# A change to a kernel

A Trainium2 kernel in raw Bass. Each change is traced through the code before it is run; then its result is given, and at the end why.

## The inputs

From the reference program:

~~~python
kernel_name = 'mk_flamingo_gated_d2_seqx_r8_4b49d9'
~~~

The reference program's inputs, by name, type and shape:

~~~text
x: float32 [8, 128, 128]
ctx_1024: float32 [8, 128, 128]
g_xattn: float32 [2]
g_ffn: float32 [2]
L0_xattn_wq: float32 [128, 128]
L0_xattn_bq: float32 [128]
L0_xattn_wk: float32 [128, 128]
L0_xattn_bk: float32 [128]
L0_xattn_wv: float32 [128, 128]
L0_xattn_bv: float32 [128]
L0_xattn_wo: float32 [128, 128]
L0_xattn_bo: float32 [128]
L0_ffn_Wg: float32 [16, 128]
L0_ffn_W1: float32 [16, 128, 128]
L0_ffn_b1: float32 [16, 128]
L0_ffn_W2: float32 [16, 128, 128]
L0_ffn_b2: float32 [16, 128]
L0_ffn_W3: float32 [16, 128, 128]
L0_ffn_b3: float32 [16, 128]
L1_xattn_Wq: float32 [128, 128]
L1_xattn_bq: float32 [128]
L1_xattn_Wk: float32 [128, 128]
L1_xattn_bk: float32 [128]
L1_xattn_Wv: float32 [128, 128]
L1_xattn_bv: float32 [128]
L1_ffn_weight: float32 [128, 128]
L1_ffn_aux_weight1: float32 [128, 128]
L1_ffn_aux_weight2: float32 [128, 128]
L1_ffn_bias: float32 [128]
~~~

## The kernel

This version passes the check below. Parts that the changes do not touch are left out, as marked.

~~~python
import numpy as np
import concourse.bass as bass
from concourse import mybir
from contextlib import ExitStack
F32 = mybir.dt.float32
F32R = mybir.dt.float32r
BF16 = mybir.dt.bfloat16
F16 = mybir.dt.float16
U32 = mybir.dt.uint32
ALU = mybir.AluOpType
ACT = mybir.ActivationFunctionType
AX = mybir.AxisListType.X
P = 128
D = 128
B = 8
HALVES = 2
HB = B // HALVES
HT = HB * P
T = B * P
H = 16
HD = D // H
# ... lines 22 to 30 left out
(W_V, W_O, W_Q1, W_K1, W_F, W_A1, W_A2, W_G, W_LOW) = (0, 256, 384, 512, 640, 768, 896, 1024, 1024 + E)
# ... lines 32 to 34 left out
MAX_ROW = HD * len(Q_PARTS)
TWO_ONES = 0x3F803F80
GROUPS = 4
GH = H // GROUPS
# ... lines 39 to 41 left out
VC = 3 * HD + 1
RING = 4
SETS = (range(0, HB), range(HB, HB + 2), range(HB + 2, B))
# ... lines 45 to 52 left out
def flamingo(nc, x, ctx_t, w_a, w_b, rows, gates, b2, w_big, b_cols, out):
    scale0 = float(HD) ** -0.5
    scale1 = float(D) ** -0.5
    web_dram = nc.dram_tensor("web_dram", [E, T], F32, kind="Internal").ap()
    stack = ExitStack()
    with stack:
        def sb(name, shape, dt=F32):
            return stack.enter_context(nc.sbuf_tensor(name, shape, dt))
        def sem(name):
            return stack.enter_context(nc.semaphore(name))
        def set_seqs(k):
            return slice(SETS[k].start, SETS[k].stop)
        def set_tok(k):
            return slice(SETS[k].start * P, SETS[k].stop * P)
        def set_cols(k):
            return slice(0, len(SETS[k]) * P)
        def norm_range(norm, k):
            return seqs_range(k) if norm <= 2 else SETS[k]
        def flat(ap):
            return ap.rearrange("p b t -> p (b t)")
        x0 = sb("x0", [P, B, D])
        x1 = sb("x1", [P, B, D])
        x2 = x0
        x3 = x1
        xn = sb("xn", [P, B, D])
        xn_t = sb("xn_t", [P, T])
        xh = sb("xh", [P, T], F32R)
        xl = sb("xl", [P, T], F32R)
# ... lines 81 to 87 stand in the diff
        b2_twice = sb("b2_twice", [E, D])
        wh = sb("wh", [P, E, 3 * D], F32R)
        wl = sb("wl", [P, E, 3 * D], F32R)
        bcol = sb("bcol", [P, E, 3])
        stats = sb("stats", [P, B, 6])
        mv = sb("mv", [P, B, 2])
        var_eps = sb("var_eps", [P, B])
        rstd = sb("rstd", [P, B])
        minus_half = sb("minus_half", [P, B])
        identb = sb("identb", [P, P], BF16)
        rest = x1[:, :, :].rearrange("p b d -> p (b d)").rearrange("p (s t) -> p s t", s=2)
# ... lines 99 to 105 stand in the diff
        negm_rows = sb("negm_rows", [2 * H, 2, P], BF16)
        o_sum = sb("o_sum", [P, 2, D])
        o_nat = sb("o_nat", [P, 2, D])
        o_t = sb("o_t", [P, 2, P])
        den = sb("den", [P, 2, H])
        wf = sb("wf", [P, 2, D])
        raw = sb("raw", [P, B, E])
# ... lines 113 to 122 left out
        wt_t = sb("wt_t", [E, T])
        with ExitStack() as first:
# ... lines 125 to 127 left out
            pe_free = flat(pe[:, :, :]).bitcast(BF16)
            parts = [once(f"parts{n}", [P, 3, HT], BF16) for n in range(2)]
            parts += [pe_free[:, n * 3 * HT:(n + 1) * 3 * HT].rearrange("p (s t) -> p s t", s=3) for n in range(2)]
            p1 = once("p1", [P, RING, GH * P], F16)
            p2 = once("p2", [P, RING, GH * P], F16)
        hh = sb("hh", [P, HRING, HT], F32R)
        hl = sb("hl", [P, HRING, HT], F32R)
        qs_free = qs[:, :, :].rearrange("p h t -> p (h t)").bitcast(F32)
# ... lines 136 to 143 stand in the diff
        den1 = sb("den1", [P, 2, B])
        ps = stack.enter_context(nc.psum_tensor("ps", [P, 8, 512], F32))
        ident = wa[:, A_ID:A_ID + P]
        x_in, ctx_in = ([sem(f"{n}_in{h}") for h in range(HALVES)] for n in ("x", "ctx"))
        wa_in, wb_in, row_in, gate_in, b2_in, bcol_in = (
            sem(n) for n in ("wa_in", "wb_in", "row_in", "gate_in", "b2_in", "bcol_in"))
        rows_in = [sem(f"rows_in{n}") for n in range(4)]
        negm_in = [sem(f"negm_in{n}") for n in range(2)]
        web_in = [sem(f"web_in{n}") for n in range(WEB)]
        raw_in = [sem(f"raw_in{n}") for n in range(len(CHUNKS))]
        wt_out = sem("wt_out")
        out_done = sem("out_done")
        vec = sem("vec")
        vec_u = sem("vec_u")
        pads, pools_ready = sem("pads"), sem("pools_ready")
        var_ready, rstd_ready, xn_ready, xn_tr, xn_t_ready = (
            sem(n) for n in ("var_ready", "rstd_ready", "xn_ready", "xn_tr", "xn_t_ready"))
        proj_ready, part1, rest_ready, part2, part3 = (
# ... lines 162 to 169 stand in the diff
        st_ready, exp_done, p2_pool, p2_vec, av_done = (
            sem(n) for n in ("st_ready", "exp_done", "p2_pool", "p2_vec", "av_done"))
        o_done, o_proj, x1_done = (sem(n) for n in ("o_done", "o_proj", "x1_done"))
        x_split, gate_mm, gate_evac, gate_exp, wts_ready, wts_tr, wt_evac, b2_ready, b2_mm, low_done = (
            sem(n) for n in ("x_split", "gate_mm", "gate_evac", "gate_exp", "wts_ready", "wts_tr", "wt_evac",
                             "b2_ready", "b2_mm", "low_done"))
        a_ready, c_ready, act_t, h0_done, mult_done, hi_done, w2_done = (
# ... lines 177 to 185 stand in the diff
        def tok(b):
            return slice(b * P, (b + 1) * P)
        def half(h):
            return slice(h * HT, (h + 1) * HT)
        def seqs(h):
            return slice(h * HB, (h + 1) * HB)
        def seqs_range(h):
            return range(h * HB, (h + 1) * HB)
# ... lines 194 to 212 left out
        def stage_bank(stage, k):
            n = ("experts", "norm 3", "queries", "scores", "probabilities", "values", "norm 4", "last").index(stage)
            return (6, 0, 2)[k] + n % 2
        def norm_bank(norm, h):
            return 4 + h if norm == 1 else (0, 6)[h] if norm == 2 else stage_bank(f"norm {norm}", h)
# ... lines 218 to 221 left out
        block = stack.enter_context(nc.Block())
        @block.sync
        def _(sp):
            x_t = x.rearrange("b t d -> t b d")
            sp.dma_start(x0[:, seqs(0), :], x_t[:, seqs(0), :]).then_inc(x_in[0], 16)
            sp.dma_start(wa[:, :], w_a).then_inc(wa_in, 16)
            sp.dma_start(x0[:, seqs(1), :], x_t[:, seqs(1), :]).then_inc(x_in[1], 16)
# ... lines 229 to 235 stand in the diff
                sp.wait_ge(pads, n + 1)
                for part, ready in enumerate((part1, part2, part3)):
                    sp.wait_ge(ready, n + 1)
                    for r, term in enumerate(terms):
                        if term == part:
                            sp.dma_start(dst[r * HD:(r + 1) * HD, :, half(n // 2)],
                                         parts[n][:, part, :]).then_inc(rows_in[n], 16)
            sp.dma_start(b2_sb[:, :], b2).then_inc(b2_in, 16)
            sp.dma_start(bcol[:, :, 1:3], b_cols).then_inc(bcol_in, 16)
            def bring_weights(c):
                lo, hi = CHUNKS[c]
                dst = w_first if c == 0 else w_rest[:, lo - EARLY:hi - EARLY, :]
                sp.dma_start(dst, w_big[:, lo:hi, :]).then_inc(raw_in[c], 16)
            sp.wait_ge(v_proj, 4)
            sp.wait_ge(k1_proj, 2)
            bring_weights(0)
            for b in range(B):
                sp.wait_ge(t_evac, t_before_negm(b) + 1)
                sp.dma_start(qs[MAX_ROW:MAX_ROW + 2, :, tok(b)], negm_rows[:, b % 2, :]).then_inc(negm_in[b % 2], 16)
            def store_weights(h):
                sp.wait_ge(wt_evac, h + 1)
                sp.dma_start(web_dram[:, half(h)], wt_t[:, half(h)]).then_inc(wt_out, 16)
                sp.wait_ge(wt_out, 16 * (h + 1))
            def spread(u, e, s, h):
                wait(sp, mult_done, u - (WEB - 1))
                sp.dma_start(web[:, s, :], web_dram[bass.ds(e, 1), half(h)].partition_broadcast(P))\
                    .then_inc(web_in[s], 16)
            sp.wait_ge(st_ready, NG)
# ... lines 264 to 269 left out
            with sp.Fori(WEB, E - WEB + 1, WEB) as e:
# ... lines 271 to 273 left out
            with sp.Fori(0, E - WEB + 1, WEB) as e:
# ... lines 275 to 277 left out
            for k in range(len(SETS)):
                sp.wait_ge(x4_done, k + 1)
                sp.dma_start(out_t[:, set_seqs(k), :], x4[:, set_seqs(k), :]).then_inc(out_done, 16)
            sp.wait_ge(out_done, 16 * len(SETS))
        @block.gpsimd
        def _(pool):
            def root(norm, k):
                bs = norm_range(norm, k)
                pool.wait_ge(var_ready, norm_count(norm, k))
# ... lines 287 to 294 stand in the diff
            pool.memset(ks[:, :, HT:T].bitcast(U32), TWO_ONES).then_inc(pads, 1)
            pool.memset(qs[:, :, HT:T].bitcast(U32), 0).then_inc(pads, 1)
# ... lines 297 to 303 stand in the diff
                pool.tensor_tensor(v_parts[:, hv, 0:HD], vf, v_parts[:, hv, HD:2 * HD], ALU.subtract).then_inc(v_done, 1)
            def split13(e):
                pool.wait_ge(w_hi, e + 1)
                pool.tensor_tensor(wl[:, bass.ds(e, 1), 0:2 * D], w_of(e)[:, :, 0:2 * D],
                                   wh[:, bass.ds(e, 1), 0:2 * D].bitcast(F32), ALU.subtract).then_inc(w13_lo, 1)
            for j in range(NG):
# ... lines 310 to 318 left out
            def weight(u, s, w):
# ... lines 320 to 323 left out
                pool.tensor_tensor(hw[:, w, :], h0[:, s, :], web[:, w, :], ALU.mult).then_inc(mult_done, 1)
# ... lines 325 to 333 left out
                weight(u, u % 2, u % WEB)
                if u == 1:
                    root(2, 1)
                if u == E + 5:
                    root(3, 0)
            for norm, k in NORMS[NORMS.index((4, 0)):]:
# ... lines 340 to 345 stand in the diff
                act.wait_ge(proj_ready, n + 1)
                act.activation(parts[n][:, 0, :], ps[:, n, :], ACT.Identity, bias=wa[:, col:col + 1]).then_inc(part1, 1)
            def second_part(n):
                act.wait_ge(rest_ready, n + 1)
                act.activation(parts[n][:, 1, :], rest[:, n % 2, :], ACT.Copy).then_inc(part2, 1)
            for h in range(HALVES):
                first_part(2 * h)
                act.wait_ge(xn_tr, h + 1)
                act.activation(xn_t[:, half(h)], ps[:, 4 + h, :], ACT.Copy).then_inc(xn_t_ready, 1)
                second_part(2 * h)
                first_part(2 * h + 1)
                second_part(2 * h + 1)
# ... lines 358 to 378 stand in the diff
            act.activation(b2_twice[:, :], b2_sb[:, :], ACT.Copy, scale=2.0).then_inc(b2_ready, 1)
            def norm_out(norm, k):
                bs = norm_range(norm, k)
                columns, src = slice(bs.start * P, bs.stop * P), ps[:, norm_bank(norm, k), 0:len(bs) * P]
                act.wait_ge(xn_tr, norm_count(norm, k))
                if norm == 2:
                    act.activation(xh[:, columns], src, ACT.Copy)
                act.activation(xn_t[:, columns], src, ACT.Copy).then_inc(xn_t_ready, 1)
            def gate_exponential(h):
                act.wait_ge(gate_evac, h + 1)
                act.activation(sg[:, seqs(h), :], raw[:, seqs(h), :], ACT.Exp, scale=-1.0).then_inc(gate_exp, 1)
            def high_w(e):
                if isinstance(e, int):
                    act.wait_ge(raw_in[[e < hi for lo, hi in CHUNKS].index(True)], 16)
                act.activation(wh[:, bass.ds(e, 1), :], w_of(e), ACT.Copy).then_inc(w_hi, 1)
            def high_h(u):
# ... lines 395 to 397 left out
                act.activation(hh[:, w, :], hw[:, w, :], ACT.Copy).then_inc(hi_done, 1)
            def first_product(u, e, s):
                act.wait_ge(a_ready, u + 1)
                wait(act, h0_done, u - 1)
                act.activation(a1[:, s, :], ps[:, s, :], ACT.Identity,
                               bias=bcol[:, bass.ds(e, 1), 1:2].rearrange("p e o -> p (e o)"))
# ... lines 404 to 409 stand in the diff
                    gate_exponential(0)
                if step in (STEP_EXP - 6, STEP_EXP - 4):
                    high_w(0 if step == STEP_EXP - 6 else 1)
                j = step - ST_LAG
                if j == 0:
                    act.wait_ge(rows_in[2], 16 * len(K_PARTS))
                    act.wait_ge(rows_in[3], 16 * len(Q_PARTS))
                if 0 <= j < NG:
                    act.wait_ge(st_ready, j + 1)
                    wait_p2(act, j - RING)
                    act.activation(pe[:, j % RING, :], ps[:, 2 + j % 2, :], ACT.Exp, scale=scale0)
                    wait(act, av_done, j - RING + 1)
                    act.activation(p1[:, j % RING, :], ps[:, 2 + j % 2, :], ACT.Exp, scale=scale0).then_inc(exp_done, 1)
                if step % GROUPS == 1:
                    b = step // GROUPS - 1
                    if 0 <= b < B:
# ... lines 426 to 428 left out
                        act.activation(negm_rows[:, b % 2, :], ps[0:2 * H, 6, 0:P // 2].bitcast(BF16),
                                       ACT.Copy).then_inc(t_evac, 1)
                    b = step // GROUPS - 4
                    if 0 <= b < B:
                        act.wait_ge(t_ready, t_before_o(b) + 1)
                        wait(act, o_proj, b - 1)
                        act.activation(o_t[:, b % 2, :], ps[:, 6, 0:P], ACT.Copy).then_inc(t_evac, 1)
# ... lines 436 to 439 left out
            def y_out(k):
                h, first = divmod(SETS[k].start, HB)
                act.wait_ge(w2_done, E * (h + 1))
                act.activation(y_t[:, set_tok(k)], ps[:, 4 + h, first * P:(first + len(SETS[k])) * P],
                               ACT.Copy).then_inc(y_evac, 1)
            def queries(k):
                act.wait_ge(q1_mm, k + 1)
                act.activation(q1_t[:, set_tok(k)], ps[:, stage_bank("queries", k), set_cols(k)], ACT.Identity,
                               bias=wa[:, A_COL + 2:A_COL + 3]).then_inc(q1_evac, 1)
            def exponentials(k):
                act.wait_ge(negm1_done, k + 1)
                for i, b in enumerate(SETS[k]):
                    e = act.activation(pr[:, b, :], ps[:, stage_bank("scores", k), tok(i)], ACT.Exp, scale=scale1,
# ... lines 453 to 460 stand in the diff
                if u >= 3:
                    high_h(u - 3)
                first_product(u, u % E, u % 2)
                if u == 4:
                    norm_out(2, 1)
                if u == 7:
# ... lines 467 to 477 left out
            late = (1, 2)
            for k in late:
                y_out(k)
            norm_out(4, 0)
            for k in late:
                norm_out(3, k)
            for k in late:
                queries(k)
            last_tanh(0)
            for k in late:
                exponentials(k)
            for k in late:
                norm_out(4, k)
            for k in late:
                last_tanh(k)
        @block.tensor
        def _(pe_):
# ... lines 495 to 497 left out
            def gate_scores(h):
                pe_.wait_ge(xn_t_ready, norm_count(2, h))
                for i in range(HB):
                    m = pe_.matmul(ps[:, gate_bank(h), i * E:(i + 1) * E], xn_t[:, tok(h * HB + i)],
                                   wb[:, W_G:W_G + E], start=True, stop=True)
                m.then_inc(gate_mm, 1)
            def turn_weights(h):
                pe_.wait_ge(wts_ready, h + 1)
                pe_.wait_ge(low_done, h + 1)
                for i in range(HB):
                    t = pe_.transpose(ps[0:E, wts_bank(h), tok(i)], wts[:, h * HB + i, :], ident)
                t.then_inc(wts_tr, 1)
            def turn_sequences(bs, bank):
                for i, b in enumerate(bs):
                    t = pe_.transpose(ps[:, bank, tok(i)], xn[:, b, :], ident)
                t.then_inc(xn_tr, 1)
            pe_.wait_ge(wa_in, 16)
            for h in range(HALVES):
                pe_.wait_ge(ctx_in[h], 16)
                pe_.matmul(ps[:, 2 * h, :], wa[:, A_WK:A_WK + D], ctx_sb[:, half(h)], start=True,
                           stop=True).then_inc(proj_ready, 1)
                pe_.wait_ge(xn_ready, h + 1)
                turn_sequences(seqs_range(h), 4 + h)
# ... lines 521 to 541 stand in the diff
                for bank, col, freed, ready in ((u % 2, 0, act_t, a_ready), (2 + u % 2, D, h0_done, c_ready)):
                    wait(pe_, freed, u - 1)
                    cols = slice(col, col + D)
                    pe_.matmul(ps[:, bank, :], wh[:, e, cols], xh[:, half(h)], start=True, stop=False)
                    pe_.matmul(ps[:, bank, :], wh[:, e, cols], xl[:, half(h)], start=False, stop=False)
# ... lines 547 to 552 stand in the diff
                if step == STEP_N2 + 3:
                    gate_scores(0)
                if step == STEP_N2 + 8:
                    turn_weights(0)
                j = step
                if j < NG:
                    b, g = divmod(j, GROUPS)
                    if j % (GROUPS * HB) == 0:
                        for n in (0, 1):
                            pe_.wait_ge(rows_in[2 * (b // HB) + n], 16 * len(Q_PARTS))
# ... lines 563 to 565 left out
                    for i in range(GH):
                        m = pe_.matmul(ps[:, j % 2, tok(i)], qs[:, g * GH + i, tok(b)], ks[:, g * GH + i, tok(b)],
# ... lines 568 to 572 left out
                if 0 <= j < NG:
# ... lines 574 to 577 left out
                    for i in range(GH):
                        m = pe_.matmul(ps[:, 2 + j % 2, tok(i)], ks[:, g * GH + i, tok(b)], qs[:, g * GH + i, tok(b)],
# ... lines 580 to 582 left out
                if 0 <= j < NG:
                    b, g = divmod(j, GROUPS)
                    if j == 0:
                        pe_.wait_ge(k1_evac, 2)
                    if j % (GROUPS * HB) == 0:
                        pe_.wait_ge(v_done, b // HB + 1)
# ... lines 589 to 591 left out
                    for i in range(GH):
                        hd = g * GH + i
                        pe_.matmul(ps[:, 4 + b % 2, hd * VC:(hd + 1) * VC], p1[:, j % RING, tok(i)],
                                   v_parts[:, b * H + hd, :], start=True, stop=True)
                        m = pe_.matmul(ps[:, 4 + b % 2, hd * VC + HD:(hd + 1) * VC], p2[:, j % RING, tok(i)],
                                       v_parts[:, b * H + hd, HD:VC], start=False, stop=True, skip_group_check=True)
                    m.then_inc(av_done, 1)
                if step % GROUPS == 1:
                    b = step // GROUPS - 1
# ... lines 601 to 606 stand in the diff
                                      identb[:, :]).then_inc(t_ready, 1)
                    b = step // GROUPS - 4
                    if 0 <= b < B:
                        pe_.wait_ge(o_done, b + 1)
                        wait(pe_, t_evac, t_before_o(b))
                        pe_.transpose(ps[:, 6, 0:P], o_nat[:, b % 2, :], ident).then_inc(t_ready, 1)
                if step % GROUPS == 2:
                    b = step // GROUPS - 4
                    if 0 <= b < B:
                        pe_.wait_ge(t_evac, t_before_o(b) + 1)
# ... lines 617 to 623 stand in the diff
                        pe_.wait_ge(low_done, 1)
                        pe_.wait_ge(wt_evac, 1)
                        pe_.wait_ge(exp_done, NG)
                    up((step - STEP_EXP) // 2)
            def down(u):
                h, e = divmod(u, E)
                pe_.wait_ge(lo_done[u % 2], u + 2 - u % 2)
                wait(pe_, w2_lo, min(u, E - 1) + 1)
                y = ps[:, 4 + h, :]
                cols = slice(2 * D, 3 * D)
# ... lines 634 to 637 left out
            def open_sum(h):
                pe_.wait_ge(wt_evac, h + 1)
                pe_.matmul(ps[:, 4 + h, :], b2_twice[:, :], wt_t[:, half(h)], start=True, stop=True).then_inc(b2_mm, 1)
            def y_back(k):
                pe_.wait_ge(y_evac, k + 1)
                for i, b in enumerate(SETS[k]):
                    t = pe_.transpose(ps[:, stage_bank("experts", k), tok(i)], y_t[:, tok(b)], ident)
                t.then_inc(y_tr, 1)
            def queries(k):
                pe_.wait_ge(xn_t_ready, norm_count(3, k))
                pe_.matmul(ps[:, stage_bank("queries", k), set_cols(k)], wb[:, W_Q1:W_Q1 + D], xn_t[:, set_tok(k)],
                           start=True, stop=True).then_inc(q1_mm, 1)
            def scores(k):
                pe_.wait_ge(q1_evac, k + 1)
                for i, b in enumerate(SETS[k]):
                    m = pe_.matmul(ps[:, stage_bank("scores", k), tok(i)], q1_t[:, tok(b)], k1_t[:, tok(b)],
                                   start=True, stop=True)
                m.then_inc(s1_mm, 1)
            def turn_probabilities(k):
                pe_.wait_ge(p_done, k + 1)
                for i, b in enumerate(SETS[k]):
                    t = pe_.transpose(ps[:, stage_bank("probabilities", k), tok(i)], pr[:, b, :], ident)
                t.then_inc(p_tr, 1)
            def by_values(k):
                pe_.wait_ge(p_evac, k + 1)
                for i, b in enumerate(SETS[k]):
                    m = pe_.matmul(ps[:, stage_bank("values", k), tok(i)], pr_t[:, b, :], v1[:, b, :],
                                   start=True, stop=True)
                m.then_inc(av1_mm, 1)
# ... lines 667 to 674 stand in the diff
            open_sum(0)
            for u in range(EARLY, 2 * E):
                if u == E:
                    pe_.wait_ge(low_done, 2)
                up(u)
                if u >= HRING:
                    down(u - HRING)
# ... lines 682 to 703 left out
            late = (1, 2)
            for k in late:
                y_back(k)
            norm_turn(4, 0)
            for k in late:
                norm_turn(3, k)
            for k in late:
                queries(k)
            last_product(0)
            for k in late:
                scores(k)
            for k in late:
                turn_probabilities(k)
            for k in late:
                by_values(k)
            for k in late:
                norm_turn(4, k)
            for k in late:
                last_product(k)
        @block.vector
        def _(dve):
# ... lines 725 to 729 left out
            def statistics(src, bs):
                for b in bs:
                    s = dve.bn_stats(stats[:, b, :], src[:, b, :])
                link(s)
                for b in bs:
                    s = dve.bn_aggr(mv[:, b, :], stats[:, b, :])
                link(s)
                dve.tensor_scalar(var_eps[:, bs.start:bs.stop], mv[:, bs.start:bs.stop, 1:2]
                                  .rearrange("p b o -> p (b o)"), EPS, None, ALU.add).then_inc(var_ready, 1)
            def scaled(src, bs):
                for b in bs:
                    s = dve.tensor_scalar(xn[:, b, :], src[:, b, :], mv[:, b, 0:1], rstd[:, b:b + 1], ALU.subtract,
                                          ALU.mult)
# ... lines 743 to 746 left out
            def norm_low(h):
                dve.wait_ge(xn_t_ready, norm_count(2, h))
                dve.tensor_tensor(xl[:, half(h)], ps[:, norm_bank(2, h), :], xh[:, half(h)].bitcast(F32),
                                  ALU.subtract).then_inc(low_done, 1)
            def gate_out(h):
                dve.wait_ge(gate_mm, h + 1)
                dve.tensor_copy(raw[:, seqs(h), :], ps[:, gate_bank(h), 0:HB * E].rearrange("p (b e) -> p b e", b=HB))\
                    .then_inc(gate_evac, 1)
            def compare_groups(h):
                r, g = raw[:, seqs(h), :], gmax[:, seqs(h), :]
                dve.memset(cand[:, seqs(h), 0:4], BIG)
# ... lines 758 to 760 left out
                mine = g.unsqueeze(3).broadcast_to([P, HB, G, G])
                other = g.unsqueeze(2).broadcast_to([P, HB, G, G])
                dve.tensor_tensor(cmp_a[:, seqs(h)], other, mine, ALU.is_gt)
                link(dve.tensor_tensor(cmp_b[:, seqs(h)], other, mine, ALU.is_ge))
            def rank_groups(h):
                above, level, place = cmp_a[:, seqs(h)], cmp_b[:, seqs(h)], rank[:, seqs(h), :]
                before = wb[:, W_LOW:W_LOW + G * G].rearrange("p (g o) -> p g o", g=G).unsqueeze(1)\
                    .broadcast_to([P, HB, G, G])
                link(dve.tensor_tensor(level, level, before, ALU.mult))
                link(dve.tensor_tensor(above, above, level, ALU.max))
                link(dve.tensor_reduce(place, above, AX, ALU.add))
            def candidates(h):
                r, place = raw[:, seqs(h), :], rank[:, seqs(h), :]
                link(dve.tensor_scalar(place, place, 2.0, -BIG, ALU.is_ge, ALU.mult))
                link(dve.tensor_tensor(cand[:, seqs(h), 4:4 + E].rearrange("p b (g e) -> p b g e", g=G),
                                       r.rearrange("p b (g e) -> p b g e", g=G),
                                       place.unsqueeze(3).broadcast_to([P, HB, G, EG]), ALU.add))
# ... lines 778 to 784 left out
            def sigmoids(h):
                sig = sg[:, seqs(h)]
                dve.wait_ge(gate_exp, h + 1)
                link(dve.tensor_scalar(sig, sig, 1.0, None, ALU.add))
                link(dve.reciprocal(sig, sig))
            def share(h):
                sig, chosen, w, total = (t[:, seqs(h)] for t in (sg, left, wts, wsum))
                link(dve.scalar_tensor_tensor(w, chosen[:, :, 4:4 + E], (BIG + TAKEN) / 2, sig, ALU.is_ge, ALU.mult))
                link(dve.tensor_reduce(total, w, AX, ALU.add))
                link(dve.reciprocal(total, total))
                link(dve.tensor_scalar(total, total, ROUTE_SCALE / 2, None, ALU.mult))
                dve.tensor_tensor(w, w, total.unsqueeze(2).broadcast_to([P, HB, E]), ALU.mult).then_inc(wts_ready, 1)
            def weights_out(h):
                dve.wait_ge(wts_tr, h + 1)
                dve.tensor_copy(wt_t[:, half(h)], ps[0:E, wts_bank(h), :]).then_inc(wt_evac, 1)
# ... lines 800 to 804 left out
            def product(u):
                e, s = u % E, u % 2
                dve.wait_ge(act_t, u + 1)
                dve.scalar_tensor_tensor(uu[:, s, :], th[:, s, :], 1.0, a1[:, s, :], ALU.add,
                                         ALU.mult).then_inc(vec_u, 1)
# ... lines 810 to 814 left out
                dve.scalar_tensor_tensor(h0[:, s, :], ps[:, 2 + s, :], bcol[:, e, 2:3], uu[:, s, :], ALU.add,
                                         ALU.mult).then_inc(h0_done, 1)
# ... lines 817 to 820 left out
            for h in range(HALVES):
                dve.wait_ge(x_in[h], 16)
                statistics(x0, seqs_range(h))
            for h in range(HALVES):
                normalise(1, h, x0)
            for n in range(4):
                col = A_COL + (1 - n % 2)
                dve.wait_ge(part1, n + 1)
                wait(dve, part2, n - 1)
                r = rest[:, n % 2, :]
                dve.scalar_tensor_tensor(r, ps[:, n, :], wa[:, col:col + 1], parts[n][:, 0, :], ALU.add,
# ... lines 832 to 851 stand in the diff
                    statistics(x1, seqs_range(0))
                if step == STEP_N2 + 1:
                    normalise(2, 0, x1)
                if step == STEP_N2 + 3:
                    norm_low(0)
                if step == STEP_N2 + 4:
# ... lines 858 to 873 left out
                if j < NG:
# ... lines 875 to 880 left out
                    if g == GROUPS - 1:
                        dve.wait_ge(max_done, j + 1)
                        wait(dve, t_ready, t_before_negm(b - 2) + 1 if b >= 2 else 0)
                        link(dve.tensor_copy(negm_parts[:, b % 2, 0:H], negm[:, b % 2, :]))
                        dve.tensor_tensor(negm_parts[:, b % 2, H:2 * H], negm[:, b % 2, :], negm_parts[:, b % 2, 0:H],
# ... lines 886 to 892 left out
                if step % GROUPS == 0:
                    b = step // GROUPS - 4
                    if 0 <= b < B:
                        dve.wait_ge(av_done, GROUPS * (b + 1))
                        wait(dve, t_ready, t_before_o(b - 2) + 1 if b >= 2 else 0)
                        o = ps[:, 4 + b % 2, 0:H * VC].rearrange("p (h v) -> p h v", h=H)
                        dve.tensor_reduce(o_sum[:, b % 2, :].rearrange("p (h d) -> p h d", h=H),
                                          o[:, :, 0:3 * HD].rearrange("p h (t d) -> p h d t", t=3), AX, ALU.add)
                        link(dve.reciprocal(den[:, b % 2, :], o[:, :, 3 * HD:VC].rearrange("p h v -> p (h v)")))
                        dve.tensor_tensor(o_nat[:, b % 2, :].rearrange("p (h d) -> p h d", h=H),
                                          o_sum[:, b % 2, :].rearrange("p (h d) -> p h d", h=H),
                                          den[:, b % 2, :].unsqueeze(2).broadcast_to([P, H, HD]),
                                          ALU.mult).then_inc(o_done, 1)
                if step % GROUPS == 3:
# ... lines 907 to 913 stand in the diff
                dve.wait_ge(y_tr, k + 1)
                link(dve.scalar_tensor_tensor(flat(x2[:, set_seqs(k), :]), ps[:, stage_bank("experts", k), set_cols(k)],
                                              tg[:, 2:3], flat(x1[:, set_seqs(k), :]), ALU.mult, ALU.add))
                statistics(x2, SETS[k])
            def maxima(k):
                dve.wait_ge(s1_mm, k + 1)
                link(dve.tensor_reduce(negm1[:, 0, set_seqs(k)],
                                       ps[:, stage_bank("scores", k), set_cols(k)].rearrange("p (b k) -> p b k", k=P),
                                       AX, ALU.max, negate=True))
                dve.tensor_scalar(negm1[:, 1, set_seqs(k)], negm1[:, 0, set_seqs(k)], scale1, None,
                                  ALU.mult).then_inc(negm1_done, 1)
            def probabilities_out(k):
                dve.wait_ge(p_tr, k + 1)
                dve.tensor_copy(flat(pr_t[:, set_seqs(k), :]),
                                ps[:, stage_bank("probabilities", k), set_cols(k)]).then_inc(p_evac, 1)
                link(dve.reciprocal(den1[:, 1, set_seqs(k)], den1[:, 0, set_seqs(k)]))
                link(dve.tensor_scalar(den1[:, 1, set_seqs(k)], den1[:, 1, set_seqs(k)], tg[:, 1:2], None, ALU.mult))
            def after_attention(k):
                dve.wait_ge(av1_mm, k + 1)
                for i, b in enumerate(SETS[k]):
                    m = dve.scalar_tensor_tensor(x3[:, b, :], ps[:, stage_bank("values", k), tok(i)],
# ... lines 935 to 946 stand in the diff
                                         x3[:, set_seqs(k), :], ALU.mult, ALU.add).then_inc(x4_done, 1)
            dve.wait_ge(x1_done, B)
            statistics(x1, seqs_range(1))
            for u in range(EARLY, 2 * E):
                if u >= 3 and u % 2:
                    low_h(u - 3)
# ... lines 953 to 980 left out
            low_h(2 * E - 2)
            low_h(2 * E - 1)
            after_attention(0)
            late = (1, 2)
            after_experts(1)
            normalise(4, 0, x3)
# ... lines 987 to 993 stand in the diff
            for k in late:
                probabilities_out(k)
            for k in late:
# ... lines 997 to 1004 stand in the diff
    import concourse.bacc as bacc
    from concourse.bass_utils import run_bass_kernel_spmd
    v = {name: np.asarray(a) for name, a in inputs.items()}
    def by_depth(a):
        return a.reshape(H, HD, -1).transpose(1, 0, 2).reshape(D, -1)
    low = np.tril(np.ones((G, G), np.float32), -1).reshape(1, G * G)
    arrays = {
        "x": v["x"],
        "ctx_t": v["ctx_1024"].reshape(T, D).T,
        "w_a": np.concatenate([
            by_depth(v["L0_xattn_wk"]).T, by_depth(v["L0_xattn_wq"]).T, np.eye(P, dtype=np.float32),
            by_depth(v["L0_xattn_bq"]), by_depth(v["L0_xattn_bk"]),
            v["L1_xattn_bq"][:, None], v["L1_xattn_bk"][:, None]], axis=1),
        "w_b": np.concatenate([
            v["L0_xattn_wv"].T, v["L1_xattn_Wv"], v["L0_xattn_wo"].T, v["L1_xattn_Wq"], v["L1_xattn_Wk"],
            v["L1_ffn_weight"].T, v["L1_ffn_aux_weight1"].T, v["L1_ffn_aux_weight2"], v["L0_ffn_Wg"].T,
            np.repeat(low, P, axis=0)], axis=1),
        "rows": np.concatenate([v["L0_xattn_bo"], v["L0_xattn_bv"], v["L1_xattn_bv"], v["L1_ffn_bias"]])[None],
# ... lines 1023 to 1025 left out
        "b_cols": np.stack([v["L0_ffn_b1"].T, v["L0_ffn_b3"].T], axis=2),
# ... lines 1027 to 1036 left out
~~~

## The check

Each version is built for the chip and then run in the instruction-level simulator with its race detector on. The run must end, and the outputs must be finite and agree with the reference within bounds. A version can fail by a data race, a semaphore race, a deadlock, NaN or inf, wrong values, a read of memory that it has not written, or a refusal by the build. The simulator fills memory that was never written with NaN and refuses most reads of bytes that still belong to an earlier tile.

## Change 1, to the kernel above

~~~diff
--- before.py
+++ after.py
@@ -81,7 +81,8 @@
         ctx_sb = sb("ctx_sb", [P, T])
         wa = sb("wa", [P, A_W])
         wb = sb("wb", [P, B_W])
-        row_sb = sb("row_sb", [P, 4 * D])
+        row_sb = sb("row_sb", [1, 4 * D])
+        ones_row = sb("ones_row", [1, P])
         gate_sb = sb("gate_sb", [P, 4])
         tg = sb("tg", [P, 4])
         b2_sb = sb("b2_sb", [E, D])
@@ -99,7 +100,8 @@
         qs = sb("qs", [P, H, T], BF16)
         ks = sb("ks", [P, H, T], BF16)
         v_parts = sb("v_parts", [P, B * H, VC], BF16)
-        v1 = sb("v1", [P, B, D])
+        values = sb("values", [P, 2, B, D])
+        v0_flat, v1 = flat(values[:, 0, :, :]), values[:, 1, :, :]
         k1_t = sb("k1_t", [P, T])
         negm = sb("negm", [P, 2, H])
         negm_parts = sb("negm_parts", [P, 2, 2 * H], BF16)
@@ -136,8 +138,8 @@
         a1, th, uu, h0 = (qs_free[:, n * T:(n + 1) * T].rearrange("p (s t) -> p s t", s=2) for n in range(4))
         web, hw = (qs_free[:, n * T:(n + 2) * T].rearrange("p (s t) -> p s t", s=4) for n in (4, 6))
         ks_free = ks[:, :, :].rearrange("p h t -> p (h t)").bitcast(F32)
-        y_t, q1_t, pr, pr_t, ff, fft, x4 = (ks_free[:, n * T:(n + 1) * T] for n in range(7))
-        pr, pr_t, ff, fft, x4 = (t.rearrange("p (b t) -> p b t", b=B) for t in (pr, pr_t, ff, fft, x4))
+        y_t, q1_t, pr, pr_t, fft, x4 = (ks_free[:, n * T:(n + 1) * T] for n in range(6))
+        pr, pr_t, fft, x4 = (t.rearrange("p (b t) -> p b t", b=B) for t in (pr, pr_t, fft, x4))
         w_first = ctx_sb[:, 0:EARLY * 3 * D].rearrange("p (e w) -> p e w", e=EARLY)
         w_rest = ks_free[:, 0:(E - EARLY) * 3 * D].rearrange("p (e w) -> p e w", e=E - EARLY)
         negm1 = sb("negm1", [P, 2, B])
@@ -162,8 +164,8 @@
             sem(n) for n in ("proj_ready", "part1", "rest_ready", "part2", "part3"))
         v_proj, v_evac, v_part1, v_rest, v_part2, v_done = (
             sem(n) for n in ("v_proj", "v_evac", "v_part1", "v_rest", "v_part2", "v_done"))
-        k1_proj, k1_evac, wf_mm, wf_evac, tg_ready, identb_ready, xb_ready, bcol_ready = (
-            sem(n) for n in ("k1_proj", "k1_evac", "wf_mm", "wf_evac", "tg_ready", "identb_ready", "xb_ready",
+        k1_proj, k1_evac, wf_mm, wf_evac, tg_ready, identb_ready, bcol_ready = (
+            sem(n) for n in ("k1_proj", "k1_evac", "wf_mm", "wf_evac", "tg_ready", "identb_ready",
                              "bcol_ready"))
         s_ready, max_done, negm_ready, t_ready, t_evac = (
             sem(n) for n in ("s_ready", "max_done", "negm_ready", "t_ready", "t_evac"))
@@ -177,9 +179,9 @@
             sem(n) for n in ("a_ready", "c_ready", "act_t", "h0_done", "mult_done", "hi_done", "w2_done"))
         lo_done = [sem(f"lo_done{n}") for n in range(2)]
         w_hi, w13_lo, w2_lo = (sem(n) for n in ("w_hi", "w13_lo", "w2_lo"))
-        y_evac, y_tr, q1_mm, q1_evac, s1_mm, negm1_done, p_done, p_tr, p_evac, av1_mm, f_mm, f_add, f_tanh, x4_done = (
+        y_evac, y_tr, q1_mm, q1_evac, s1_mm, negm1_done, p_done, p_tr, p_evac, av1_mm, f_mm, f_tanh, x4_done = (
             sem(n) for n in ("y_evac", "y_tr", "q1_mm", "q1_evac", "s1_mm", "negm1_done", "p_done", "p_tr", "p_evac",
-                             "av1_mm", "f_mm", "f_add", "f_tanh", "x4_done"))
+                             "av1_mm", "f_mm", "f_tanh", "x4_done"))
         def wait(eng, s, count):
             if not isinstance(count, int) or count > 0:
                 eng.wait_ge(s, count)
@@ -229,7 +231,7 @@
             for h in range(HALVES):
                 sp.dma_start(ctx_sb[:, half(h)], ctx_t[:, half(h)]).then_inc(ctx_in[h], 16)
             sp.dma_start(wb[:, :], w_b).then_inc(wb_in, 16)
-            sp.dma_start(row_sb[:, :], rows.partition_broadcast(P)).then_inc(row_in, 16)
+            sp.dma_start(row_sb[:, :], rows).then_inc(row_in, 16)
             sp.dma_start(gate_sb[:, :], gates.partition_broadcast(P)).then_inc(gate_in, 16)
             for n in range(4):
                 dst, terms = (qs, Q_PARTS) if n % 2 else (ks, K_PARTS)
@@ -287,8 +289,9 @@
                 pool.tensor_tensor(rstd[:, bs.start:bs.stop], var_eps[:, bs.start:bs.stop],
                                    minus_half[:, bs.start:bs.stop], ALU.pow).then_inc(rstd_ready, 1)
             pool.memset(minus_half[:, :], -0.5).then_inc(pools_ready, 1)
+            pool.memset(ones_row[:, :], 1.0).then_inc(pools_ready, 1)
             pool.memset(ks[:, :, 0:HT].bitcast(U32), TWO_ONES).then_inc(pads, 1)
-            pool.wait_ge(pools_ready, 1)
+            pool.wait_ge(pools_ready, 2)
             for h in range(HALVES):
                 root(1, h)
             pool.memset(qs[:, :, 0:HT].bitcast(U32), 0).then_inc(pads, 1)
@@ -297,7 +300,7 @@
             pool.memset(v_parts[:, :, VC - 1:VC], 1.0).then_inc(pools_ready, 1)
             for h in range(HALVES):
                 hv = slice(h * HB * H, (h + 1) * HB * H)
-                vf = flat(xn[:, seqs(h), :]).rearrange("p (n d) -> p n d", d=HD)
+                vf = v0_flat[:, half(h)].rearrange("p (n d) -> p n d", d=HD)
                 pool.wait_ge(v_part1, h + 1)
                 pool.tensor_tensor(vf, vf, v_parts[:, hv, 2 * HD:3 * HD], ALU.subtract).then_inc(v_rest, 1)
                 pool.wait_ge(v_part2, h + 1)
@@ -340,6 +343,8 @@
                 root(norm, k)
         @block.scalar
         def _(act):
+            act.wait_ge(pools_ready, 1)
+            act.activation(stats[:, 0, 0:1], minus_half[:, 0:1], ACT.Exp)
             act.wait_ge(wa_in, 16)
             def first_part(n):
                 col = A_COL + (1 - n % 2)
@@ -358,21 +363,28 @@
             act.activation(identb[:, :], ident, ACT.Copy).then_inc(identb_ready, 1)
             act.wait_ge(gate_in, 16)
             act.activation(tg[:, :], gate_sb[:, :], ACT.Tanh).then_inc(tg_ready, 1)
+            def values_out(n):
+                act.wait_ge(v_proj, n + 1)
+                act.activation(values[:, :, 2 * n:2 * n + 2, :],
+                               ps[:, 6 + n % 2, :].rearrange("p (i w d) -> p w i d", i=2, w=2),
+                               ACT.Copy).then_inc(v_evac, 1)
+            def values_parts(h):
+                hv = slice(h * HB * H, (h + 1) * HB * H)
+                vf = v0_flat[:, half(h)].rearrange("p (n d) -> p n d", d=HD)
+                act.wait_ge(v_evac, 2 * h + 2)
+                act.activation(v_parts[:, hv, 2 * HD:3 * HD], vf, ACT.Copy).then_inc(v_part1, 1)
+                act.wait_ge(v_rest, h + 1)
+                act.activation(v_parts[:, hv, HD:2 * HD], vf, ACT.Copy).then_inc(v_part2, 1)
+            values_out(0)
+            values_out(1)
             for h in range(HALVES):
                 act.wait_ge(k1_proj, h + 1)
                 act.activation(k1_t[:, half(h)], ps[:, 4 + h, :], ACT.Identity,
                                bias=wa[:, A_COL + 3:A_COL + 4]).then_inc(k1_evac, 1)
-            for n in range(2):
-                act.wait_ge(wf_mm, n + 1)
-                act.activation(wf[:, n, :], ps[:, 7, 0:D], ACT.Copy).then_inc(wf_evac, 1)
-            act.wait_ge(pools_ready, 2)
-            for h in range(HALVES):
-                hv = slice(h * HB * H, (h + 1) * HB * H)
-                vf = flat(xn[:, seqs(h), :]).rearrange("p (n d) -> p n d", d=HD)
-                act.wait_ge(v_evac, 2 * h + 2)
-                act.activation(v_parts[:, hv, 2 * HD:3 * HD], vf, ACT.Copy).then_inc(v_part1, 1)
-                act.wait_ge(v_rest, h + 1)
-                act.activation(v_parts[:, hv, HD:2 * HD], vf, ACT.Copy).then_inc(v_part2, 1)
+            values_out(2)
+            values_out(3)
+            act.wait_ge(pools_ready, 3)
+            values_parts(0)
             act.wait_ge(bcol_in, 16)
             act.activation(bcol[:, :, 0:1], bcol[:, :, 1:2], ACT.Copy, scale=0.5).then_inc(bcol_ready, 1)
             act.wait_ge(b2_in, 16)
@@ -404,6 +416,12 @@
                 act.activation(th[:, s, :], ps[:, s, :], ACT.Tanh, scale=0.5,
                                bias=bcol[:, bass.ds(e, 1), 0:1].rearrange("p e o -> p (e o)")).then_inc(act_t, 1)
             for step in range(STEPS):
+                if step in (2, 3):
+                    n = step - 2
+                    act.wait_ge(wf_mm, n + 1)
+                    act.activation(wf[:, n, :], ps[:, 7, 0:D], ACT.Copy).then_inc(wf_evac, 1)
+                if step == 6:
+                    values_parts(1)
                 if step == STEP_N2 + 2:
                     norm_out(2, 0)
                 if step == STEP_N2 + 4:
@@ -453,8 +471,9 @@
                                        bias=negm1[:, 1, b:b + 1], accum_out=den1[:, 0, b:b + 1])
                 e.then_inc(p_done, 1)
             def last_tanh(k):
-                act.wait_ge(f_add, k + 1)
-                act.activation(fft[:, set_seqs(k), :], ff[:, set_seqs(k), :], ACT.Tanh).then_inc(f_tanh, 1)
+                act.wait_ge(f_mm, k + 1)
+                act.activation(flat(fft[:, set_seqs(k), :]), ps[:, stage_bank("last", k), set_cols(k)],
+                               ACT.Tanh).then_inc(f_tanh, 1)
             for u in range(EARLY, 2 * E):
                 if u + AHEAD < E:
                     high_w(u + AHEAD)
@@ -521,21 +540,21 @@
                 pe_.wait_ge(xn_t_ready, h + 1)
                 pe_.matmul(ps[:, 2 * h + 1, :], wa[:, A_WQ:A_WQ + D], xn_t[:, half(h)], start=True,
                            stop=True).then_inc(proj_ready, 1)
-            pe_.wait_ge(wb_in, 16)
-            for n in range(4):
+            def project_values(n):
                 wait(pe_, v_evac, n - 1)
                 for i in range(2):
-                    m = pe_.matmul(ps[:, 6 + n % 2, i * 2 * D:(i + 1) * 2 * D], ctx_sb[:, tok(2 * n + i)],
-                                   wb[:, W_V:W_V + 2 * D], start=True, stop=True)
+                    v = ps[:, 6 + n % 2, i * 2 * D:(i + 1) * 2 * D]
+                    pe_.matmul(v, ctx_sb[:, tok(2 * n + i)], wb[:, W_V:W_V + 2 * D], start=True, stop=False)
+                    m = pe_.matmul(v, ones_row[:, :], row_sb[:, D:3 * D], start=False, stop=True)
                 m.then_inc(v_proj, 1)
+            pe_.wait_ge(wb_in, 16)
+            pe_.wait_ge(row_in, 16)
+            pe_.wait_ge(pools_ready, 2)
+            project_values(0)
+            project_values(1)
             for h in range(HALVES):
                 pe_.matmul(ps[:, 4 + h, :], wb[:, W_K1:W_K1 + D], ctx_sb[:, half(h)], start=True,
                            stop=True).then_inc(k1_proj, 1)
-            pe_.wait_ge(v_evac, 4)
-            pe_.matmul(ps[:, 7, 0:D], wb[:, W_A1:W_A1 + D], wb[:, W_A2:W_A2 + D], start=True,
-                       stop=True).then_inc(wf_mm, 1)
-            pe_.wait_ge(wf_evac, 1)
-            pe_.matmul(ps[:, 7, 0:D], wb[:, W_F:W_F + D], wf[:, 0, :], start=True, stop=True).then_inc(wf_mm, 1)
             def up(u):
                 h, e = divmod(u, E)
                 wait(pe_, w13_lo, min(u, E - 1) + 1)
@@ -547,6 +566,15 @@
                     pe_.matmul(ps[:, bank, :], wl[:, e, cols], xh[:, half(h)], start=False,
                                stop=True).then_inc(ready, 1)
             for step in range(STEPS):
+                if step in (1, 2):
+                    project_values(step + 1)
+                if step == 3:
+                    pe_.wait_ge(v_evac, 4)
+                    pe_.matmul(ps[:, 7, 0:D], wb[:, W_A1:W_A1 + D], wb[:, W_A2:W_A2 + D], start=True,
+                               stop=True).then_inc(wf_mm, 1)
+                if step == 4:
+                    pe_.wait_ge(wf_evac, 1)
+                    pe_.matmul(ps[:, 7, 0:D], wb[:, W_F:W_F + D], wf[:, 0, :], start=True, stop=True).then_inc(wf_mm, 1)
                 if step == STEP_N2 + 2:
                     pe_.wait_ge(max_done, NG)
                     norm_turn(2, 0)
@@ -601,6 +629,7 @@
                     if 0 <= b < B:
                         if b == 0:
                             pe_.wait_ge(identb_ready, 1)
+                            pe_.wait_ge(v_evac, 4)
                         pe_.wait_ge(negm_ready, b + 1)
                         wait(pe_, t_evac, t_before_negm(b))
                         pe_.transpose(ps[0:2 * H, 6, 0:P // 2].bitcast(BF16), negm_parts[:, b % 2, :],
@@ -617,7 +646,8 @@
                         if b == 0:
                             pe_.wait_ge(wf_evac, 2)
                         wait(pe_, x1_done, b)
-                        pe_.matmul(ps[:, 7, 0:D], o_t[:, b % 2, :], wb[:, W_O:W_O + D], start=True,
+                        pe_.matmul(ps[:, 7, 0:D], o_t[:, b % 2, :], wb[:, W_O:W_O + D], start=True, stop=False)
+                        pe_.matmul(ps[:, 7, 0:D], ones_row[:, :], row_sb[:, 0:D], start=False,
                                    stop=True).then_inc(o_proj, 1)
                 if step in (STEP_EXP, STEP_EXP + 2):
                     if step == STEP_EXP:
@@ -667,8 +697,9 @@
             def last_product(k):
                 pe_.wait_ge(xn_t_ready, norm_count(4, k))
                 for i, b in enumerate(SETS[k]):
-                    m = pe_.matmul(ps[:, stage_bank("last", k), tok(i)], xn_t[:, tok(b)], wf[:, 1, :],
-                                   start=True, stop=True)
+                    f = ps[:, stage_bank("last", k), tok(i)]
+                    pe_.matmul(f, xn_t[:, tok(b)], wf[:, 1, :], start=True, stop=False)
+                    m = pe_.matmul(f, ones_row[:, :], row_sb[:, 3 * D:4 * D], start=False, stop=True)
                 m.then_inc(f_mm, 1)
             pe_.wait_ge(o_done, B)
             pe_.wait_ge(b2_ready, 1)
@@ -832,20 +863,7 @@
                                          ALU.subtract).then_inc(rest_ready, 1)
                 dve.wait_ge(part2, n + 1)
                 dve.tensor_tensor(parts[n][:, 2, :], r, parts[n][:, 1, :], ALU.subtract).then_inc(part3, 1)
-            dve.wait_ge(row_in, 16)
-            dve.wait_ge(xn_tr, HALVES)
-            for n in range(4):
-                dve.wait_ge(v_proj, n + 1)
-                bank = ps[:, 6 + n % 2, :].rearrange("p (i w) -> p i w", i=2)
-                bv = row_sb[:, D:3 * D]
-                two = slice(2 * n, 2 * n + 2)
-                dve.tensor_tensor(xn[:, two, :], bank[:, :, 0:D], bv[:, 0:D].unsqueeze(1).broadcast_to([P, 2, D]),
-                                  ALU.add)
-                dve.tensor_tensor(v1[:, two, :], bank[:, :, D:2 * D],
-                                  bv[:, D:2 * D].unsqueeze(1).broadcast_to([P, 2, D]), ALU.add).then_inc(v_evac, 1)
             dve.wait_ge(tg_ready, 1)
-            dve.scalar_tensor_tensor(x0[:, :, :], row_sb[:, 0:D].unsqueeze(1).broadcast_to([P, B, D]), tg[:, 0:1],
-                                     x0[:, :, :], ALU.mult, ALU.add).then_inc(xb_ready, 1)
             for step in range(STEPS):
                 if step == STEP_N2:
                     dve.wait_ge(x1_done, HB)
@@ -907,7 +925,6 @@
                     b = step // GROUPS - 4
                     if 0 <= b < B:
                         dve.wait_ge(o_proj, b + 1)
-                        dve.wait_ge(xb_ready, 1)
                         dve.scalar_tensor_tensor(x1[:, b, :], ps[:, 7, 0:D], tg[:, 0:1], x0[:, b, :], ALU.mult,
                                                  ALU.add).then_inc(x1_done, 1)
             def after_experts(k):
@@ -935,12 +952,6 @@
                                                  den1[:, 1, b:b + 1], x2[:, b, :], ALU.mult, ALU.add)
                 link(m)
                 statistics(x3, SETS[k])
-            def last_bias(k):
-                dve.wait_ge(f_mm, k + 1)
-                dve.tensor_tensor(ff[:, set_seqs(k), :],
-                                  ps[:, stage_bank("last", k), set_cols(k)].rearrange("p (b d) -> p b d", d=D),
-                                  row_sb[:, 3 * D:4 * D].unsqueeze(1).broadcast_to([P, len(SETS[k]), D]),
-                                  ALU.add).then_inc(f_add, 1)
             def result(k):
                 dve.wait_ge(f_tanh, k + 1)
                 dve.scalar_tensor_tensor(x4[:, set_seqs(k), :], fft[:, set_seqs(k), :], tg[:, 3:4],
@@ -987,7 +998,6 @@
             after_experts(2)
             for k in late:
                 normalise(3, k, x2)
-            last_bias(0)
             for k in late:
                 maxima(k)
             result(0)
@@ -997,8 +1007,6 @@
                 after_attention(k)
             for k in late:
                 normalise(4, k, x3)
-            for k in late:
-                last_bias(k)
             for k in late:
                 result(k)
 def kernel(**inputs):
~~~

### Trace

1. The hunks in order.
- `row_sb` becomes [1, 512]; `ones_row` [1, 128] is new.
- `v1` becomes half of `values` [P, 2, B, D]; `v0_flat` is the other half.
- `ff` goes from `ks_free`; `fft` and `x4` move down to slots 4 and 5.
- Semaphores `xb_ready` and `f_add` go.
- SP loads `rows` into one partition.
- Pool: one more memset on `pools_ready`; its root wait becomes 2; `vf` is now in `v0_flat`.
- ACT start: a wait and an Exp from `minus_half` into `stats[:, 0, 0:1]`.
- ACT: `values_out`, `values_parts`, moved `wf` copies (steps 2, 3) and `values_parts(1)` (step 6).
- ACT `last_tanh` reads PSUM.
- PE: `project_values` with a bias matmul, split between prologue and steps 1, 2; `wf` products at steps 3, 4; an added `v_evac` wait; bias matmuls for `o_proj` and `last_product`.
- DVE: loses the value evacuation, the `x0` update, the `xb_ready` wait and `last_bias`.

2. Space. `values` adds 4096 bytes per partition, `ones_row` 512. `row_sb` on one partition still takes 2048 bytes. The full total cannot be formed, since allocation lines are left out, so nothing is claimed from it.

3. `pools_ready` counts. Pool raises it to 1 after `minus_half`, 2 after `ones_row`, 3 after the `v_parts` ones. ACT's first wait is 1 and reads `minus_half`; PE waits 2 and reads `ones_row`; ACT waits 3 before `values_parts(0)`. All increments come from one engine, in a fixed sequence, so each count names its write. The old ACT wait of 2 became 3, which matches the inserted memset.

4. Bias matmul legality. `pe_.matmul(v, ones_row[:, :], row_sb[:, D:3 * D], start=False, stop=True)` has K=1, M=128, N=256, both operands on partition 0 and fp32. Output is half a bank. For i=0 the product starts and the bias accumulates; i=1 then starts in the same bank and clears its written-bits, but the i=0 group has finished, so its data stays (PSUM page of the Trainium skill: bits are cleared, not data). `row_in` >= 16 and `pools_ready` >= 2 stand before the first read. `o_proj` and `last_product` close each group the same way before opening the next.

5. Value layout. `ps[:, 6 + n % 2, :]` as (i w d) -> w i d gives [P, 2, 2, 128], and `values[:, :, 2n:2n+2, :]` has that shape. w=0 takes columns 0:128 plus `row_sb[D:2D]`, w=1 the rest plus `row_sb[2D:3D]`: same sums as before. The output gate is also unchanged: `tg0*(o@W + bo) + x0` equals the former x0 + tg0*bo with tg0*(o@W).

6. Banks 6 and 7. n=0, 1 go into 6, 7 with no wait; n=2 at step 1 needs `v_evac` 1, n=3 at step 2 needs 2. The `wf` product in bank 7 needs `v_evac` 4. The first negm transpose into bank 6 (step 5, b=0) now waits `v_evac` 4. `o_proj` in bank 7 at b=0 waits `wf_evac` 2. No overlap remains.

7. Could the split deadlock? ACT runs `values_out(2)` and `(3)` before its loop, needing `v_proj` 4, which PE raises at step 2. PE steps 0 to 2 need the `rows_in` transfers, whose parts ACT and DVE finished earlier, and printed lines show no need of ACT's loop there. `wf` on ACT step 2 needs PE step 3; PE step 4 then needs `wf_evac` 1. Pool stalls at `v_part1` 2 until ACT's step 6. ACT before that step would have to need Pool's p2 work; `negm_rows` for b=0 is evacuated only at ACT step 5, and the transposed scores use the rows brought from it, so no exponential is expected earlier. `ST_LAG` itself is in left-out lines. No cycle shows.

8. `xn` reuse. The removed `dve.wait_ge(xn_tr, HALVES)` guarded DVE's write into `xn`, which no longer happens. The next DVE write to `xn` is norm 2, after `part1` 4; that needs `proj_ready` 4, which PE posts after both `turn_sequences`. Closed.

9. `v0_flat` chain: ACT writes, waits its own `v_evac` 2h+2, posts `v_part1`; Pool subtracts in place, posts `v_rest`; ACT reads for the middle part. Ordered. `fft` at slot 4 is written after `f_mm` and read after `f_tanh`; ordered.

10. The new first ACT instruction: `act.activation(stats[:, 0, 0:1], minus_half[:, 0:1], ACT.Exp)`. It writes four bytes per partition of `stats`, and carries no `then_inc`. Who else touches `stats[:, 0, 0]`? DVE's `s = dve.bn_stats(stats[:, b, :], src[:, b, :])` with b=0 writes all six words, and `bn_aggr(mv[:, b, :], stats[:, b, :])` reads them.

11. Is there an order? DVE reaches this after `dve.wait_ge(x_in[h], 16)`, h=0. `x_in[0]` is raised by SP's first DMA, which waits for nothing from ACT. ACT waits only `pools_ready` 1, raised by Pool, which needs nothing from DVE there. So neither engine waits for the other.

12. Could a later ACT increment serve? ACT's first one is `part1`, after `proj_ready`. DVE waits `part1` only after both `statistics(x0, ...)` and both `normalise(1, ...)`. That is after the contested write and read. Lines 725 to 729 are left out, but the Exp posts no increment a wait there could name; the first later ACT increment that could order it is `part1`, and the printed place for a wait on that is later.

13. The architecture page of the Trainium skill says engines run independently and order only through semaphores, with unsynchronised access to the same memory a hazard. Timing would often put the Exp before the x load finishes, yet an activation table load delays it, and no printed line makes timing an order. If the Exp lands between bn_stats and bn_aggr, sequence 0's first statistics word becomes exp(-0.5), about 0.61.

14. Weighing. Counts, banks, layout and arithmetic close on printed lines. The remaining fault is the warm-up Exp into `stats[:, 0, 0:1]`, unordered against DVE's first `bn_stats` and `bn_aggr` on every schedule; it occurs at the very start, before any other place. The forecast is a data race reported on `stats` between ACT and DVE.

Verdict before the run: it fails with a data race (chance of passing: 10 in 100).

### Result

The version failed with a data race.

~~~text
RaceCondition: Single-core race (core 0)
WRITE(stats) without proper synchronization with prior op WRITE(stats) which is Activation instruction #1, but this WRITE is only synchronized with Activation instructions through #0.
Prior Instruction I-532 : ACT Activation wait:S[pools_ready]>=1 out=[dt.float32@stats_set:[[48, 128], [1, 1]]] in=[dt.float32@minus_half_set:[[8, 128], [1, 1]], 0, 1, 0] func=ActivationFunctionType.Exp 
Current Instruction I-2423 : DVE BNStats wait:S[x_in0]>=16 out=[dt.float32@stats_set:[[48, 128], [1, 6]]] in=[dt.float32@x0_set:[[1024, 128], [1, 128]]] 
~~~

## Trying a fix

Steps 10 to 14 found it: prior write I-532 is the new warm-up Exp, ACT instruction #1; current write I-2423 is DVE's first `bn_stats`, synchronized only through ACT #0. The Exp needs a target no other engine writes; `tg` is ACT's own, overwritten before `tg_ready`, and costs no space.

~~~diff
--- before.py
+++ after.py
@@ -345,5 +345,5 @@
         def _(act):
             act.wait_ge(pools_ready, 1)
-            act.activation(stats[:, 0, 0:1], minus_half[:, 0:1], ACT.Exp)
+            act.activation(tg[:, 0:1], minus_half[:, 0:1], ACT.Exp)
             act.wait_ge(wa_in, 16)
             def first_part(n):
~~~

`stats` is again DVE's alone. The later Tanh rewrites all of `tg`; before it ACT waits `rest_ready`, which DVE raises after `part1`, an ACT increment later than the Exp, so even the two ACT writes are ordered. Printed readers of `tg` follow `tg_ready`. No count or space total changes. The risk left is a second fault hidden by the first, such as a cycle over the moved value copies resting on `ST_LAG`. Chance of passing: 86 in 100.

The patched version passed the check.

The run confirms that the race on `stats` is gone and that no second fault stops the build or the simulator; the patched version was not run on a chip. The patch cures the fault: the Exp stays as the first activation, with no added wait or buffer and nothing of the change given up. The run covers all hunks together and tests none alone. The printed lines show no other place to mend.

## Why change 1 failed

The deciding rule is the architecture page's in the Trainium skill: engines run in parallel, and unsynchronised access to the same memory is a real hazard. Before the change no printed ACT instruction wrote `stats`, so its printed writes were DVE's alone. On a chip an Exp landing between `bn_stats` and `bn_aggr` would spoil sequence 0's statistics; whether timing brings that about is not run.

The trace in hindsight. Steps 10 to 12 decided it and hold. Step 12 leaned on printed lines for a part left out; the message bears it out. Step 7 rested in part on the unseen `ST_LAG`, and step 2 could not form the space total; the patched version keeps those lines and passes, which settles both for the build and simulator. The corruption in step 13 remains not run.

To carry over. When a warm-up instruction is added for its side effect, check who else reads or writes its scratch output. Either choose bytes that no other engine touches, with its own engine's later accesses ordered too, or order the accesses: let the warm-up instruction, or a later compute instruction of its engine, raise a semaphore that the other engine waits on before it touches them. Here the second holds for `tg`, which ACT rewrites and then signals with `tg_ready`. A target that another engine uses is also allowed if such an order stands.
